# A change to a kernel

A Trainium2 kernel in raw Bass. Each change is traced through the code before it is run; then its result is given, and at the end why.

## The inputs

From the reference program:

~~~python
kernel_name = 'mk_xattn_ffn_d4_seqx_r8_f1ecb8'
~~~

The reference program's inputs, by name, type and shape:

~~~text
x: float32 [16, 64, 512]
ctx_4096: float32 [16, 64, 512]
L0_xattn_Wq: float32 [64, 64]
L0_xattn_bq: float32 [64]
L0_xattn_Wk: float32 [64, 64]
L0_xattn_bk: float32 [64]
L0_xattn_Wv: float32 [64, 64]
L0_xattn_bv: float32 [64]
L0_xattn_Wo: float32 [64, 64]
L0_xattn_bo: float32 [64]
L0_ffn_w_gate: float32 [256, 512]
L0_ffn_s_wgate: float32 [256]
L0_ffn_w_up: float32 [256, 512]
L0_ffn_s_wup: float32 [256]
L0_ffn_w_down: float32 [512, 256]
L0_ffn_s_wdown: float32 [512]
L0_ffn_inv_gate: float32 [512]
L0_ffn_inv_up: float32 [512]
L0_ffn_inv_inter: float32 [256]
L1_xattn_Wq: float32 [512, 4096]
L1_xattn_Wk: float32 [512, 1024]
L1_xattn_Wv: float32 [512, 1024]
L1_xattn_Wo: float32 [4096, 512]
L1_xattn_q_norm_w: float32 [128]
L1_xattn_k_norm_w: float32 [128]
L1_ffn_weight: float32 [512, 512]
L1_ffn_bias: float32 [512]
L2_xattn_Wq: float32 [512, 512]
L2_xattn_Wk: float32 [512, 128]
L2_xattn_Wv: float32 [512, 128]
L2_xattn_Wo: float32 [512, 512]
L2_ffn_A: float32 [64, 16, 512]
L2_ffn_B: float32 [64, 512, 16]
L2_ffn_Wr: float32 [64, 512]
L3_xattn_Wq: float32 [1536, 512]
L3_xattn_Wk: float32 [384, 512]
L3_xattn_Wv: float32 [384, 512]
L3_xattn_Wo: float32 [512, 1536]
L3_ffn_weight_q3: int32 [8192, 32]
L3_ffn_weight_ranges: float16 [8192, 2]
L3_ffn_bias: float16 [512]
~~~

## The kernel

This version passes the check below. Parts that the changes do not touch are left out, as marked.

~~~python
from contextlib import ExitStack
import numpy as np
import concourse.bass as bass
from concourse import mybir
F32 = mybir.dt.float32
F32R = mybir.dt.float32r
BF16 = mybir.dt.bfloat16
F16 = mybir.dt.float16
I32 = mybir.dt.int32
ALU = mybir.AluOpType
ACT = mybir.ActivationFunctionType
AX = mybir.AxisListType.X
ADD, SUB, MUL, MAX, MIN = ALU.add, ALU.subtract, ALU.mult, ALU.max, ALU.min
NT = 8
# ... lines 15 to 19 left out
def view(ap, offset, dims):
    return bass.AP(tensor=ap.tensor, offset=ap.offset + offset, ap=[list(ap.ap[0])] + [list(d) for d in dims])
# ... lines 22 to 25 left out
def pipeline(starts, stages, first=()):
    at = {s: i for i, s in enumerate(starts)}
    ks = sorted(reversed(range(len(stages))), key=lambda k: stages[k][0] not in first)
# ... lines 29 to 40 left out
def stage_order():
    order = []
    def run(steps, *pipes):
        n = 0
        while steps is None or n < steps:
            for k, p in enumerate(pipes):
                got = next(p, None)
# ... lines 48 to 50 left out
                else:
                    order.extend(got)
            n += 1
    def together(stages, *sides):
        for k in range(len(stages) + 1):
            for side, at in sides:
                if at == k:
                    run(1, side)
            if k < len(stages) and stages[k] is not None:
                order.append(stages[k])
    def unit_steps(n, stages):
        for step in range(n + max(late for _, late in stages)):
            yield [(name, step - late) if 0 <= step - late < n else None for name, late in stages]
    def batch_steps(n, stages):
        for step in range(n + max(late for _, late, _ in stages)):
            yield [(name, on(step - late)) for name, late, on in stages
                   if 0 <= step - late < n and on(step - late) is not None]
    def odd(u):
# ... lines 69 to 76 stand in the diff
    l1 = [("l1_q", 0), ("l1_b", 1), ("l1_t", 2), ("l1_k", 0), ("l1_s", 1), ("l1_n", 0), ("l1_z", 1), ("l1_v", 2),
          ("l1_d", 3)]
    f1 = ["f1_stats", "f1_norm", "f1_quant", "f1_wait", "f1_turn", "f1_mm", "l2_stats", "l2_rows", "l2_turn"]
    ffn1 = pipeline([3 * t for t in range(NT)], [(s, None if s == "f1_wait" else every) for s in f1])
    l2_kv = pipeline(range(4), [("l2_kv", every)])
# ... lines 82 to 90 left out
    f3 = ["f3_stats", "f3_rows", "f3_turn", "f3_wait", "f3_mm"]
    ffn3 = pipeline([2 * t + 1 for t in range(NT)], [(s, None if s == "f3_wait" else every) for s in f3])
    order.append(("begin", 0))
    att0, att1 = unit_steps(4 * NT, l0), unit_steps(8 * NT, l1)
    for step in range(4 * NT + 4):
# ... lines 96 to 105 stand in the diff
            order.append(("l0_bias", 0))
# ... lines 107 to 113 stand in the diff
    order.append(("l1_load", 0))
    for _ in range(4):
        together(next(att1), (ffn0, 3), (ffn0, 6), (ffn0, 9))
    order.append(("f1_begin", 0))
    for step, stages in enumerate(att1, 7):
        sides = {64: [(l2_kv, 0)], 65: [(l2_kv, 0), (l2_kv, 3)], 66: [(l2_kv, 0)]}.get(step, [])
        if step < 59:
            together(stages)
        elif step == 59:
            together(stages, (ffn1, 9))
        else:
            together(stages, *sides, (ffn1, 4), (ffn1, 8), (ffn1, 9))
    order.append(("l2_begin", 0))
    for step in range(16 + 6):
        for name, i in next(pipe2):
            if name == "ffn1":
                for k in range(3):
                    if step == 0 and k != 1:
                        order.extend([("l2_q", k), ("l2_q", k + 1)])
                    if step == 1 and k == 0:
                        order.append(("l2_q", 4))
                    run(1, ffn1)
            elif name == "l2_q":
                order.extend((name, j) for j in i)
            else:
                order.append((name, i))
        if 3 <= step < 7:
            order.extend(("f2_split", j) for j in range(2 * step - 6, 2 * step - 4))
        if step == 7:
            order.append(("f2_begin", 0))
        if step == 13:
            order.append(("l3_load", 0))
    order.append(("l3_begin", 0))
    for step, stages in enumerate(pipe2):
        turns = [s for s in stages if s[0] == "l3_turn"]
        order.extend([s for s in stages if s not in turns] + kv.get(step, []) + turns)
        if step == 1:
            order.append(("l3_first", 0))
    order.extend(("l3_q", j) for j in range(4))
    order.append(("l3_main", 0))
    order.extend([("l3_q", 4), ("l3_q", 5), ("l3_keys", 3)])
    for step, stages in enumerate(att3):
# ... lines 156 to 159 left out
        if step < 27:
            together(stages)
        else:
            together(stages, (ffn3, 2), (ffn3, len(stages)))
    run(None, ffn3)
    order.append(("end", 0))
    for t in range(NT):
        k = order.index(("f0_turn", t)) + 1
        k += [s for s, _ in order[k:]].index("l0_weigh" if t < NT - 2 else "l1_k") + 1
        order.insert(k, ("f0_turn_u", t))
# ... lines 170 to 259 left out
        self.bank, self.n = bank, n
# ... lines 261 to 269 left out
PSUM = psum_table()
def layer_norms():
    stats, rows = {}, {}
    for stage, i in ORDER:
        if stage == "l0_norm" and i % 4 == 0:
            stats["l0", i // 4] = len(stats)
        elif stage.endswith("_stats"):
            stats[stage[:2], i] = len(stats)
        if stage == "l0_rows" and i % 4 == 0:
            rows["l0", i // 4] = len(rows)
        elif stage in ("f0_norm", "f1_norm") or stage.endswith("_rows") and stage != "l0_rows":
# ... lines 281 to 289 left out
class Gate:
    def __init__(self, e, own):
        self.e, self.own, self.n, self.met = e, own, 0, {}
    def wait_ge(self, sem, value):
        if value > self.met.get(sem.name, 0):
            self.e.wait_ge(sem, value)
            self.met[sem.name] = value
    def mark(self, ins):
        self.n += 1
        ins.then_inc(self.own, 1)
class PoolGate(Gate):
    def __init__(self, e, own):
        super().__init__(e, own)
# ... lines 303 to 309 left out
def build_program(nc, d, out):
    ctx = ExitStack()
    with ctx:
        def sb(name, shape, dt=F32):
            return ctx.enter_context(nc.sbuf_tensor(name, shape, dt))
        def sem(name):
            return ctx.enter_context(nc.semaphore(name))
        S = Signals()
        full = [sem(f"bank{b}_full") for b in range(8)]
        free = [sem(f"bank{b}_free") for b in range(8)]
        for use in PSUM.values():
            use.full, use.free = full[use.bank], free[use.bank]
        S.dve, S.act, S.pool = sem("dve_step"), sem("act_step"), sem("pool_step")
        S.mv, S.rstd, S.xn, S.xa = sem("ln_stats"), sem("ln_rstd"), sem("ln_rows"), sem("ln_rows_act")
        S.zero, S.zp, S.two = sem("dve_constants"), sem("pool_constants"), sem("l0_wo_masked")
        S.cp, S.qx, S.band = sem("l0_windows"), sem("l0_q_masked"), sem("l0_band")
        S.exp0, S.rc0, S.pn0 = sem("l0_exp"), sem("l0_reciprocal"), sem("l0_probs")
        S.mg, S.qs, S.qg, S.qu = sem("f0_smoothed"), sem("f0_step"), sem("f0_q_gate"), sem("f0_q_up")
        S.sg, S.sx, S.it, S.mi, S.qi = (sem("f0_gate"), sem("f0_exp"), sem("f0_inter"), sem("f0_inter_smoothed"),
                                        sem("f0_q_inter"))
        S.f0h, S.f0l = sem("f0_high"), sem("f0_low")
        S.x0f, S.cth, S.ctl = sem("f0_x"), sem("ctx_high"), sem("ctx_low")
        S.xh, S.ss, S.v, S.rr = sem("x_high"), sem("l1_squares"), sem("l1_v"), sem("l1_rms")
        S.wkh, S.wkl, S.w2h, S.w2l = sem("w1_high"), sem("w1_low"), sem("w2kv_high"), sem("w2kv_low")
        S.w3h, S.w3l, S.w3kh, S.w3kl = sem("w3_high"), sem("w3_low"), sem("w3kv_high"), sem("w3kv_low")
        S.f3h, S.f3l = sem("f3_high"), sem("f3_low")
        S.wo3h, S.wo3l, S.oh3 = sem("wo3_high"), sem("wo3_low"), sem("l3_out_high")
        S.wqh, S.wql, S.woh, S.wol = sem("wq_high"), sem("wq_low"), sem("wo_high"), sem("wo_low")
        S.m, S.r, S.pn, S.oh = sem("att_max"), sem("att_reciprocal"), sem("att_probs"), sem("att_out_high")
        S.f2h, S.f2l = sem("f2_high"), sem("f2_low")
        S.mx4, S.xb = sem("mxfp4"), sem("x_bias")
        S.kx, S.m2, S.r2, S.p2 = sem("l2_k_masked"), sem("l2_max"), sem("l2_reciprocal"), sem("l2_probs")
        S.e2 = sem("l2_exp")
        S.vx = sem("l2_v_zero")
        S.nm, S.g2, S.w3f = sem("f2_max"), sem("f2_exp"), sem("f3_weight")
# ... lines 345 to 348 left out
        D.w0, D.pad, D.band, D.wo = sem("d_w0"), sem("d_pad"), sem("d_band"), sem("d_wo0")
# ... lines 350 to 357 left out
        def bank(use):
            return banks[use.bank // 2][:, 512 * (use.bank % 2):512 * (use.bank % 2) + 512]
# ... lines 360 to 372 left out
        CXf = [sb(n, [128, 8192])[:, :] for n in ("CXhf", "CXlf")]
        cT, LT = CXf[1], CXf[0]
# ... lines 375 to 413 left out
            def al(n, dt=F32):
                k = n if dt in (F32, I32) else (n + 1) // 2
                a = big[:, pos[0]:pos[0] + k]
                pos[0] += k
                assert pos[0] <= hi <= BIG, (pos[0], hi)
                return a if dt == F32 else a.bitcast(dt)
            return al
        def slots(al, n, size, dt=F32):
            return [al(size, dt) for _ in range(n)]
# ... lines 423 to 426 left out
        def x_tiles(part, c, t, n):
            return view(part, c * 2048 + t * 256 + 64, [[256, n], [1, 128]])
        def x_tile(part, t):
            return view(part, t * 256 + 64, [[2048, 4], [1, 128]])
        def f0_high(k, c, n=1):
            return view((CXh, CXl)[k], c * 2048 + (NT - 2) * 256 + 64, ([[2048, n]] if n > 1 else []) + [[256, 2], [1, 128]])
        def f0_parts(j):
            if j < 4:
                k, c = divmod(j, 2)
                x, y = [w[:, 512 * c:512 * c + 512].rearrange("p (c t n) -> p c t n", c=2, t=2) for w in (wgu[k], (wgl, wul)[k])]
                return x, f0_high(k, 2 * c, 2), y
            c = slice(0, 512) if j == 4 else slice(512, 768)
# ... lines 439 to 445 left out
        def f2_parts(j):
            c = slice(512 * j, 512 * j + 512)
# ... lines 448 to 450 left out
        def ctx_rows(part, c, half):
            return view(part, c * 2048 + half * 1024, [[256, 4], [192, 2], [1, 64]])
        def three(xh, xl, yh, yl):
            return (xh, yh), (xh, yl), (xl, yh)
        def q2_rows(b, rp):
            lo = (b % 2 * 2 + rp) * 2048 + b // 2 * 256 + 64
            return CXf[1][:, lo:lo + 128]
# ... lines 458 to 476 stand in the diff
        s0 = slots(al, 6, 12)
        g0, u0, e0, it0 = al(256), al(256), al(256), al(256, BF16)
        mg, mgp = al(1), al(1)
        xi0 = e0
        al = carve(R0 + 22792, RW)
# ... lines 482 to 484 left out
        al = carve(RW, BIG)
        wq1, w1 = al(2048), al(1024)
        wo1 = [big[:, R1 + 2048:R1 + 4096]] + [big[:, RF:RF + 2048]] * 7
        al = carve(R0, R1)
        sq, ss, rr = slots(al, 2, 128), slots(al, 2, 8), slots(al, 2, 8)
        m1, z1, r1 = slots(al, 2, 4), slots(al, 2, 4), slots(al, 2, 4)
        qn, kn, v1 = slots(al, 2, 512), slots(al, 2, 256), slots(al, 4, 256)
        QT, KT, E1, PT1 = slots(al, 2, 512), slots(al, 2, 256), slots(al, 2, 512), slots(al, 2, 512)
        al = carve(RF + 2048, R0 + 27288)
# ... lines 494 to 496 left out
        am4, s4 = slots(al, 2, 16), slots(al, 2, 16)
        e4, r4, q4, xT4 = al(512), al(512), slots(al, 2, 512, BF16), slots(al, 2, 512, BF16)
        al = carve(RW, BIG)
        w2q, w2kv = al(2048).rearrange("p (c r n) -> p c r n", c=4, r=4), al(1024)
        al = carve(RF, RF + 8)
        km = al(4)
        al = carve(R0, R0 + 9784)
        KX, VXa, sm = slots(al, 2, 256), al(640), slots(al, 6, 512)
        VX = [VXa[:, 128 * k:128 * k + 128] for k in range(5)]
        PT2, O2 = slots(al, 2, 1024), slots(al, 2, 512)
        m2, z2, r2 = slots(al, 4, 8), slots(al, 2, 8), slots(al, 2, 8)
        al = carve(R0 + 12384, R0 + 17504)
        w2o = al(2048).rearrange("p (r n) -> p r n", r=4)
        K2, V2 = al(1024), al(2048)
        al = carve(R0 + 9784, R0 + 12384)
        s5, s51, s52 = slots(al, 2, 64), slots(al, 2, 64), slots(al, 2, 64)
        m51, m52, nm, g5 = slots(al, 2, 8), slots(al, 2, 8), slots(al, 2, 2), slots(al, 2, 64)
        hg, hT = al(1024), al(1024)
        wr = quarters(big[:, R0 + 19040:R0 + 19296])
        al = carve(RF + 8, RW)
        wa = al(4096)
        wb = al(4096).rearrange("p (j n) -> p j n", j=8)
        al = carve(R0, R0 + 8192)
# ... lines 520 to 524 left out
        al = carve(R0 + 28256, RW)
        m3, z3, r3 = slots(al, 2, 4), slots(al, 2, 4), slots(al, 2, 4)
        al = carve(RW, BIG)
        E3, PT3 = slots(al, 2, 512), [al(512), big[:, R0 + 11832:R0 + 12344]]
# ... lines 529 to 531 left out
        mn, mx = [x.bitcast(F16) for x in CXf]
# ... lines 533 to 554 left out
        def xn_user(kind, t):
            if kind == "l0":
                return PSUM["l0_qk", 4 * t, "q"]
# ... lines 558 to 570 left out
        def tensor_program(pe):
# ... lines 572 to 595 left out
            def l0_bias(_):
                p = PSUM["l0_bias", 0, "bo"]
                on.wait_ge(D.wo, 16)
                pe.matmul(bank(p)[:, 0:1], wob, bv0, start=True, stop=True).then_inc(p.full, 1)
            def l0_qk(u):
                t, g = divmod(u, 4)
# ... lines 602 to 604 left out
                p = PSUM["l0_qk", u, "q"]
                on.wait_ge(D.w0, 16)
                rows_made(on, "l0", t)
                on.wait_ge(p.free, p.n)
                pe.matmul(bank(p), wq0, xn[:, XN["l0", t] % 2, :], start=True, stop=True).then_inc(p.full, 1)
                p = PSUM["l0_qk", u, "k"]
# ... lines 611 to 647 stand in the diff
                on.wait_ge(D.ident, 16)
                on.wait_ge(p.free, p.n)
                for i in range(4):
                    a = pe.transpose(bank(p)[:, i * 128:i * 128 + 128], em[u % 3][:, i * 128:i * 128 + 128], ident[:, :])
                a.then_inc(p.full, 1)
            def l0_weigh(u):
                pT, pv = PSUM["l0_turn", u, "T"], PSUM["l0_project", u, "v"]
                on.wait_ge(pT.free, pT.n + 1)
                on.wait_ge(pv.free, pv.n + 1)
# ... lines 657 to 668 stand in the diff
            def l0_out(u):
                for k in range(2):
                    pa = PSUM["l0_weigh", u, k]
                    on.wait_ge(pa.free, pa.n + 1)
# ... lines 673 to 681 stand in the diff
                turn_ints(PSUM["f0_turn", t, "g"], xg0, 4)
            def f0_turn_u(t):
                on.wait_ge(S.qu, t + 1)
                turn_ints(PSUM["f0_turn_u", t, "u"], xu0, 4)
            def f0_gate(t):
# ... lines 687 to 689 left out
                for k, (turned, q, lo) in enumerate(((PSUM["f0_turn", t, "g"], qgT, wgl), (PSUM["f0_turn_u", t, "u"], quT, wul))):
                    on.wait_ge(turned.free, turned.n + 1)
                    for c in range(4):
                        x = q[:, c * 128:c * 128 + 128]
                        pe.matmul(bank(p)[:, 256 * k:256 * k + 256], x, f0_high(k, c), start=(c == 0), stop=False,
                                  skip_group_check=True)
                        a = pe.matmul(bank(p)[:, 256 * k:256 * k + 256], x, lo[:, c * 256:c * 256 + 256],
                                      start=False, stop=(c == 3), skip_group_check=True)
# ... lines 698 to 701 left out
            def f0_down(t):
# ... lines 703 to 707 left out
                pe.matmul(bank(p), x0, wdh[:, 0:512], start=True, stop=False, skip_group_check=True)
                pe.matmul(bank(p), x0, wdl[:, 0:512], start=False, stop=False, skip_group_check=True)
                pe.matmul(bank(p)[:, 0:256], x1, wdh[:, 512:768], start=False, stop=False, skip_group_check=True)
                pe.matmul(bank(p)[:, 0:256], x1, wdl[:, 512:768], start=False, stop=True, skip_group_check=True)
                pe.matmul(bank(p)[:, 256:512], x1.bitcast(F32), wd[:, 768:1024], start=False, stop=True,
                          skip_group_check=True).then_inc(p.full, 1)
            def l1_q(i):
                h, t = divmod(i, NT)
# ... lines 716 to 726 left out
            def l1_k(i):
                h, t = divmod(i, NT)
# ... lines 729 to 731 left out
                for s in range(2):
                    n = 0
                    for c in range(4):
                        on.wait_ge(S.wkl, 2 * h + c // 2 + 1)
                        for x, y in three(CXh, CXl, wkh, wkl):
                            a = pe.matmul(bank(p)[:, s * 256:s * 256 + 256], kv_rows(x, c, 2 * t + s),
                                          y[:, 256 * c:256 * c + 256], start=(n == 0), stop=(n == 11),
                                          skip_group_check=True)
# ... lines 740 to 841 left out
            def l2_s(b):
# ... lines 843 to 845 left out
                halves = [PSUM["l2_s", b, k] for k in range(2)]
# ... lines 847 to 952 left out
            def l3_q(j):
# ... lines 954 to 958 left out
                for n in range(9 * part, 9 * part + 9):
                    k, m = divmod(n, 12)
# ... lines 961 to 969 left out
            def l3_a(i):
                h, t = divmod(i, NT)
# ... lines 972 to 980 left out
                for s in range(2):
                    for k in range(2):
                        c0 = (2 * (t % 4) + s) * 256 + k * 128
                        a = pe.matmul(bank(p)[:, (2 * s + k) * 128:(2 * s + k) * 128 + 128],
                                      Q3[i // 4 % 2][0:96, c0:c0 + 128], k3_rows(2 * t + s, h, 1, slice(0, 96)),
                                      start=(s + k == 0), stop=True, skip_group_check=True)
# ... lines 987 to 989 left out
            def l3_v(i):
                h, t = divmod(i, NT)
# ... lines 992 to 1000 left out
            def f3_mm(t):
# ... lines 1002 to 1006 left out
                for x, y in three(CXh, CXl, w3fh, w3fl):
                    if n == 8:
                        lt_ready("f3", t)
                    for c in range(4):
                        a = pe.matmul(bank(p), x_rows(x, c, t), y[:, 512 * c:512 * c + 512],
# ... lines 1012 to 1018 stand in the diff
                      f2_a=f2_a, f2_h=f2_h, f2_b=f2_b, f2_o=f2_o, l3_keys=l3_keys, l3_values=l3_values, l3_q=l3_q, l3_a=l3_a, l3_t=l3_t,
                      l3_v=l3_v, l3_c=l3_c, f3_mm=f3_mm)
            for stage, i in ORDER:
                if stage in do:
                    do[stage](i)
                elif stage in ("l1_turn", "l2_turn", "f2_turn", "l3_turn", "f3_turn"):
                    turn(stage[:2], i)
        def vector_program(v):
            on = Gate(v, S.dve)
            def x_ready(kind, t):
                if kind == "l0":
# ... lines 1030 to 1032 left out
                else:
                    use = {"f0": ("l0_out", 4 * t + 3, "o"), "f1": ("l1_d", 56 + t, "p"), "l2": ("f1_mm", t, "p"),
# ... lines 1035 to 1105 left out
            def begin(_):
                for k in range(2):
                    v.memset(view(CPt[k], 0, [[520, 2], [1, 8]]), 0.0).then_inc(S.zero, 1)
                v.memset(bandb, 0.0).then_inc(S.zero, 1)
                for k in range(2):
                    for edge in (0, 520):
                        v.memset(view(Kbd[k], edge, [[560, 2], [1, 8]]), 0.0).then_inc(S.zero, 1)
                v.memset(mg, -MAGIC).then_inc(S.zero, 1)
                v.memset(mgp, MAGIC).then_inc(S.zero, 1)
            def l0_bias(_):
# ... lines 1116 to 1119 left out
                v.tensor_tensor(bo0, bo_raw, bank(p)[:, 0:1], ADD).then_inc(p.free, 1)
            def l0_norm(u):
                if u % 4 == 0:
                    stats("l0", u // 4)
            def l0_rows(u):
                if u % 4 == 0:
                    rows("l0", u // 4)
            def l0_scores(u):
                p = PSUM["l0_scores", u, "S"]
                s3, p3 = [x.rearrange("p (g k) -> p g k", k=32) for x in (em[u % 3], bank(p))]
                on.wait_ge(p.full, p.n + 1)
                on.mark(v.tensor_reduce(mx0[u % 2], p3, AX, MAX))
                if u >= 3:
                    turned = PSUM["l0_turn", u - 3, "T"]
                    on.wait_ge(turned.full, turned.n + 1)
                on.wait_ge(S.dve, on.n)
                v.tensor_tensor(s3, p3, bc(mx0[u % 2], 32), SUB).then_inc(p.free, 1)
            def l0_sum(u):
# ... lines 1138 to 1142 left out
            def l0_out(u):
                t, g = divmod(u, 4)
                p, x = PSUM["l0_out", u, "o"], X[:, t, g * 128:g * 128 + 128]
                bo = PSUM["l0_bias", 0, "bo"]
                on.wait_ge(bo.free, bo.n + 1)
# ... lines 1148 to 1406 left out
            do = dict(begin=begin, l0_bias=l0_bias, l0_norm=l0_norm, l0_rows=l0_rows, l0_scores=l0_scores, l0_sum=l0_sum,
                      l0_out=l0_out, f0_split=f0_split, f0_quant=f0_quant, f0_quant_u=f0_quant_u, f0_gate=f0_gate,
# ... lines 1409 to 1412 left out
            for stage, i in ORDER:
                if stage in do:
                    do[stage](i)
# ... lines 1416 to 1421 left out
                elif stage in ("l0_rows", "l1_rows", "f3_rows"):
                    rows(stage[:2], i)
        def scalar_program(a):
            on = Gate(a, S.act)
            def turn(kind, t):
# ... lines 1427 to 1430 left out
                if kind == "f2":
                    a.copy(whole_rows(t), quarters(bank(p)))
                if (kind, t) in SPLIT:
                    a.copy(x_tile(CXh, t), quarters(bank(p))).then_inc(S.xh, 1)
                else:
                    a.copy(x_tile(LT, t), quarters(bank(p))).then_inc(p.free, 1)
# ... lines 1437 to 1443 left out
            def high_parts(hi, raw, n, loaded, n_loaded, high):
                on.wait_ge(loaded, n_loaded)
                for j in range(n):
                    c = slice(512 * j, 512 * j + 512)
                    a.copy(hi[:, c], raw[:, c]).then_inc(high, 1)
            def begin(_):
                a.dma_start(w0, d["w0"]).then_inc(D.w0, 16)
                for r in 0, 64:
                    a.dma_start(band[r:r + 16], d["band"]).then_inc(D.band, 16)
                a.dma_start(pad[0:16], d["pad"]).then_inc(D.pad, 16)
                a.dma_start(wo_raw, d["wo0"]).then_inc(D.wo, 16)
                on.wait_ge(D.band, 32)
                on.wait_ge(S.zero, 3)
                for r in 0, 64:
# ... lines 1458 to 1464 stand in the diff
                p = PSUM["l0_project", u, "v"]
                on.wait_ge(p.full, p.n + 1)
                if u >= 4:
                    w = PSUM["l0_weigh", u - 4, 1]
                    on.wait_ge(w.full, w.n + 1)
                a.copy(VW[u % 4], bank(p)).then_inc(p.free, 1)
            def l0_qk(u):
                t, g = divmod(u, 4)
                if g:
                    return
                p, k = PSUM["l0_qk", u, "q"], PSUM["l0_qk", u, "k"]
                on.wait_ge(p.full, p.n + 1)
                on.wait_ge(D.w0, 16)
                on.wait_ge(S.qx, 4 * (t - 1))
# ... lines 1479 to 1481 left out
                if t >= 2:
                    s = PSUM["l0_scores", 4 * t - 5, "S"]
                    on.wait_ge(s.full, s.n + 1)
                for s in range(2):
                    y = a.activation(K0[t % 2][:, s, 8:520], bank(k), ACT.Identity, bias=bk0[:, s:s + 1],
                                     scale=own[:, s:s + 1])
                y.then_inc(k.free, 1)
            def l0_scores(u):
                p = PSUM["l0_scores", u, "S"]
                on.wait_ge(p.free, p.n + 1)
                a.activation(em[u % 3], em[u % 3], ACT.Exp, scale=8 ** -0.5).then_inc(S.exp0, 1)
            def l0_turn(u):
                p = PSUM["l0_turn", u, "T"]
                on.wait_ge(p.full, p.n + 1)
                if u >= 2:
                    w = PSUM["l0_weigh", u - 2, 1]
                    on.wait_ge(w.full, w.n + 1)
                a.copy(PT0[u % 2], bank(p)).then_inc(p.free, 1)
            def l0_weigh(u):
                if u >= 2:
                    o = PSUM["l0_out", u - 2, "o"]
                    on.wait_ge(o.full, o.n + 1)
# ... lines 1504 to 1510 stand in the diff
                    on.wait_ge(D.ct, 128)
                    a.copy(ctx_rows(CXh, c, half), ctx_rows(cT, c, half)).then_inc(S.cth, 1)
            def to_steps(x, rr_, n, done):
                on.wait_ge(S.qs, n)
                on.wait_ge(S.zero, 9)
                a.activation(x, x, ACT.Identity, bias=mgp, scale=rr_).then_inc(done, 1)
            def f0_split(j):
                x, hi, _ = f0_parts(j)
                on.wait_ge(D.f0, 144)
                a.copy(hi, x).then_inc(S.f0h, 1)
# ... lines 1521 to 1546 left out
            def l1_begin(_):
                read = PSUM["l0_scores", 4 * NT - 1, "S"]
# ... lines 1549 to 1552 left out
            def squares(i, p, first, width):
                on.wait_ge(p.full, p.n + 1)
                for j in range(4 if first == 0 else 2):
                    if first + j or i >= 2:
                        on.wait_ge(S.act, on.n)
                    y = a.activation(sq[i % 2], bank(p)[:, j * width:j * width + 128], ACT.Square,
                                     accum_out=ss[i % 2][:, first + j:first + j + 1])
                    if first + j < 5:
                        on.mark(y)
                return y
            def l1_q(i):
                h, t = divmod(i, NT)
# ... lines 1565 to 1605 left out
            def turn_probs(p, pt, weighed):
# ... lines 1607 to 1609 left out
                a.copy(pt, bank(p)).then_inc(p.free, 1)
# ... lines 1611 to 1626 left out
            def copy_bf16(p, dst):
                on.wait_ge(p.full, p.n + 1)
                a.copy(dst, quarters(bank(p).bitcast(BF16)[:, 0:512])).then_inc(p.free, 1)
# ... lines 1630 to 1685 left out
            def f2_split(j):
# ... lines 1687 to 1689 left out
                a.copy(hi, x).then_inc(S.f2h, 1)
# ... lines 1691 to 1696 left out
            def f2_b(t):
# ... lines 1698 to 1700 left out
                for n in range(2):
                    p = PSUM["f2_b", t, n]
                    on.wait_ge(p.full, p.n + 1)
                    a.copy(hT[:, n * 512:n * 512 + 512], bank(p)).then_inc(p.free, 1)
# ... lines 1705 to 1752 left out
            def l3_c(i):
# ... lines 1754 to 1758 left out
                if 22 <= i < 26:
# ... lines 1760 to 1762 left out
                    a.copy(w3fh[:, 512 * j:512 * j + 512], w3f[:, 512 * j:512 * j + 512]).then_inc(S.f3h, 1)
            do = dict(begin=begin, l0_bias=l0_bias, l0_qk=l0_qk, l0_project=l0_project, l0_scores=l0_scores, l0_turn=l0_turn,
                      l0_weigh=l0_weigh, f0_split=f0_split, f0_quant=f0_quant, f0_quant_u=f0_quant_u, f0_quant2=f0_quant2, f0_turn=f0_turn, f0_turn_u=f0_turn_u, f0_gate=f0_gate, f0_turn2=f0_turn2, l0_ctx=l0_ctx, l1_begin=l1_begin, l1_keys=l1_keys, l1_q=l1_q, l1_k=l1_k,
# ... lines 1766 to 1775 left out
        def pool_program(g):
# ... lines 1777 to 1799 left out
            def l0_bias(_):
                g.dma_start(qw, d["qw"]).then_inc(D.nw, 16)
                g.dma_start(kw, d["kw"]).then_inc(D.nw, 16)
            def l0_norm(u):
# ... lines 1804 to 1807 left out
                C_ = CP[u % 3]
# ... lines 1809 to 1814 left out
                for s in range(2):
                    on.wait_ge(*on.last)
                    g.tensor_copy(view(C_[64 * s:64 * s + 64], s * 32, [[128, 4], [64, 2], [1, 32]]),
                                  view(cn[64 * s:64 * s + 64], k * 128, [[32, 4], [16, 2], [1, 32]])).then_inc(*on.to(S.cp))
            def l0_mask(u):
# ... lines 1820 to 1827 left out
                g.tensor_tensor(
# ... lines 1829 to 1831 left out
                    hm.unsqueeze(1).unsqueeze(3).broadcast_to([128, 8, 4, 16]), MUL).then_inc(*on.to(S.qx))
            def l0_sum(u):
# ... lines 1834 to 1863 left out
            def l0_ctx(u):
# ... lines 1865 to 1949 left out
            do = dict(begin=begin, l0_bias=l0_bias, l0_norm=l0_norm, l0_mask=l0_mask, l0_sum=l0_sum, l0_ctx=l0_ctx, f0_norm=f0_norm,
# ... lines 1951 to 1957 left out
        def sync_program(s):
# ... lines 1959 to 1984 left out
            def l0_norm(u):
# ... lines 1986 to 1989 left out
                on.wait_ge(S.cp, 8 * t)
# ... lines 1991 to 2077 left out
            def l3_c(i):
                h, t = divmod(i, NT)
# ... lines 2080 to 2082 left out
                j, part = divmod(i - 2, 4)
# ... lines 2084 to 2102 left out
            do = dict(begin=begin, l0_norm=l0_norm, l1_begin=l1_begin, l1_keys=l1_keys, l1_load=l1_load, l1_k=l1_k, l1_d=l1_d, f1_begin=f1_begin,
                      l2_begin=l2_begin, f2_begin=f2_begin, l3_load=l3_load, l3_first=l3_first, l3_keys=l3_keys, l3_main=l3_main,
                      l3_q=l3_q, l3_v=l3_v, l3_c=l3_c, end=end)
            for stage, i in ORDER:
                if stage in do:
                    do[stage](i)
# ... lines 2109 to 2115 left out
def host_layout(i):
    c = np.ascontiguousarray
    m = {}
    x, ctx = i["x"], i["ctx_4096"]
    m["x"] = x.reshape(8, 128, 512)
    m["cn"] = c(ctx.reshape(8, 128, 512).transpose(1, 0, 2))
    m["cT"] = c(ctx.reshape(8, 2, 64, 4, 128).transpose(4, 3, 1, 0, 2))
    m["ident"] = np.eye(128, dtype=np.float32)
    def diag(w):
        z = np.zeros((128, 128), np.float32)
# ... lines 2126 to 2139 stand in the diff
        m["pad"][b, 128 + 64 + 32 * b + 24:128 + 64 + 32 * b + 32] = -1.0
        m["pad"][b, 256:384] = np.where(order // 64 == b, np.tile(i["L0_xattn_bv"], 2)[order], 0.0)
    def rep(a, dt=np.float32):
        return np.tile(np.asarray(a)[None, :], (128, 1))
    def rows(w, k):
        return c(w.reshape(k, 128, -1).transpose(1, 0, 2))
    m["wg"] = rows(i["L0_ffn_w_gate"].T, 4).reshape(128, 1024)
    m["wu"] = rows(i["L0_ffn_w_up"].T, 4).reshape(128, 1024)
    m["wd"] = rows(i["L0_ffn_w_down"].T, 2).reshape(128, 1024)
# ... lines 2149 to 2151 left out
    w1 = np.zeros((8, 128, 5120), np.float32)
    for h in range(8):
        a = np.concatenate([i["L1_xattn_Wk"][:, h * 128:h * 128 + 128], i["L1_xattn_Wv"][:, h * 128:h * 128 + 128]], 1)
        w1[h, :, :2048] = rows(i["L1_xattn_Wq"][:, h * 512:h * 512 + 512], 4).reshape(128, 2048)
        w1[h, :, 2048:3072] = rows(a, 4).reshape(128, 1024)
        w1[h, :, 3072:] = rows(i["L1_xattn_Wo"][h * 512:h * 512 + 512], 4).reshape(128, 2048)
# ... lines 2158 to 2162 left out
    m["w2q"] = c(rows(i["L2_xattn_Wq"], 4).reshape(128, 4, 8, 4, 16).transpose(0, 1, 3, 2, 4))
    m["w2q"] = m["w2q"].reshape(128, 4, 4, 128)
    m["w2kv"] = rows(np.concatenate([i["L2_xattn_Wk"], i["L2_xattn_Wv"]], 1), 4).reshape(128, 1024)
    m["w2o"] = c(i["L2_xattn_Wo"].reshape(8, 4, 16, 512).transpose(0, 2, 1, 3).reshape(128, 4, 512))
    g = np.arange(128) // 16
    m["km"] = (g[:, None] % 4 == np.arange(4)[None, :]).astype(np.float32)
    m["wr"] = rows(i["L2_ffn_Wr"].T, 4).reshape(128, 256)
    m["wa"] = rows(i["L2_ffn_A"].reshape(1024, 512).T, 4).reshape(128, 4096)
    m["wb"] = rows(i["L2_ffn_B"].transpose(0, 2, 1).reshape(1024, 512), 8)
    packed = np.concatenate([np.r_[96 * k:96 * k + 96, 288 + 32 * k:320 + 32 * k] for k in range(3)])
    m["w3kv"] = np.concatenate([rows(i["L3_xattn_Wk"][packed].T, 4).reshape(128, 1536),
                                rows(i["L3_xattn_Wv"].T, 4).reshape(128, 1536)], 1)
    w3 = np.zeros((4, 128, 3072), np.float32)
    for h in range(4):
        w3[h, :, :1536] = rows(i["L3_xattn_Wq"][h * 384 + packed].T, 4).reshape(128, 1536)
        w3[h, :, 1536:] = rows(i["L3_xattn_Wo"][:, h * 384 + packed].T, 3).reshape(128, 1536)
    m["w3"] = w3
    m["q3"] = rows(i["L3_ffn_weight_q3"].reshape(512, 512).T, 4).reshape(128, 2048)
    rg = i["L3_ffn_weight_ranges"].reshape(512, 16, 2)
    for k, n in (("mn", 0), ("mx", 1)):
        m[k] = rows(np.repeat(rg[:, :, n].T, 32, axis=0), 4).reshape(128, 4, 2, 2, 128).transpose(0, 1, 3, 2, 4)
    m["b3"] = rep(i["L3_ffn_bias"])
    q, k = np.arange(16)[:, None], np.arange(32)[None, :]
    inside = np.where((k >= q) & (k <= q + 15), 0.0, NEG)
    m["band"] = np.concatenate([p[None, :] % 16 == q, np.tile(inside, 16)], 1).astype(np.float32)
    return m
def kernel(**inputs):
    import concourse.bacc as bacc
    from concourse.bass_utils import run_bass_kernel_spmd
    arrays = {k: np.ascontiguousarray(v) for k, v in host_layout({k: np.asarray(v) for k, v in inputs.items()}).items()}
# ... lines 2193 to 2199 left out
~~~

## The check

Each version is built for the chip and then run in the instruction-level simulator with its race detector on. The run must end, and the outputs must be finite and agree with the reference within bounds. A version can fail by a data race, a semaphore race, a deadlock, NaN or inf, wrong values, a read of memory that it has not written, or a refusal by the build. The simulator fills memory that was never written with NaN and refuses most reads of bytes that still belong to an earlier tile.

## Change 1, to the kernel above

~~~diff
--- before.py
+++ after.py
@@ -69,8 +69,8 @@
         return u // 2 if u % 2 else None
     def queries_at(u):
         return [u + 3] if 2 <= u < 13 else None
-    l0 = [("l0_mask", 2), ("l0_rows", 1), ("l0_out", 7), ("l0_sum", 4), ("l0_ctx", 7), ("l0_weigh", 6), ("l0_turn", 5),
-          ("l0_scores", 3), ("l0_project", 2), ("l0_norm", 0), ("l0_qk", 1)]
+    l0 = [("l0_mask", 2), ("l0_rows", 1), ("l0_out", 7), ("l0_sum", 4), ("l0_ctx", 7), ("l0_weigh", 6), ("l0_half", 3),
+          ("l0_turn", 5), ("l0_second", 3), ("l0_scores", 3), ("l0_project", 2), ("l0_norm", 0), ("l0_qk", 1)]
     f0 = ["f0_stats", "f0_norm", "f0_quant", "f0_quant_u", "f0_turn", "f0_gate", "f0_silu", "f0_quant2", "f0_turn2",
           "f0_down", "l1_stats", "l1_rows", "l1_turn"]
     ffn0 = pipeline([8 * t + 21 for t in range(NT)], [(s, every) for s in f0])
@@ -96,10 +96,10 @@
         if step == 4 * NT + 1:
             order.append(("l1_keys", 0))
         if step == 4 * NT + 3:
-            together(next(att0), (ffn0, 7), (ffn0, 9))
+            together(next(att0), (ffn0, 9), (ffn0, 11))
             order.insert(order.index(("f0_down", 5)) + 1, ("l1_begin", 0))
         else:
-            together(next(att0), (ffn0, 7), (ffn0, 9))
+            together(next(att0), (ffn0, 9), (ffn0, 11))
         if 6 <= step < 9:
             order.extend([("f0_split", 2 * step - 12), ("f0_split", 2 * step - 11)])
         if step == 5:
@@ -107,7 +107,7 @@
     late = iter(())
     for step in range(3):
         first, second = next(att0), next(att1)
-        together(first[:7], (late, 6), (ffn0, 7))
+        together(first[:9], (late, 7), (ffn0, 9))
         if step == 0:
             late = iter([[second.pop(5)]])
         together(second, (ffn0, 1))
@@ -458,19 +458,19 @@
         al = carve(R0, R0 + 6456)
         Kbd, qs, em, PT0 = slots(al, 2, 2 * 560), slots(al, 2, 512), slots(al, 3, 512), slots(al, 2, 512)
         K0 = [b.rearrange("p (b n) -> p b n", b=2) for b in Kbd]
-        wo0 = al(4 * 128).rearrange("p (h n) -> p h n", h=4)
+        wo0 = al(2 * 128).rearrange("p (h n) -> p h n", h=2)
         bo0 = al(1)
         mx0, su0, rc0 = slots(al, 2, 16), slots(al, 2, 16), slots(al, 2, 16)
         al = carve(R1, R1 + 6144)
-        Qx, VW, AV = slots(al, 2, 512), slots(al, 4, 512), slots(al, 2, 512)
+        Qx, VW, AV = slots(al, 2, 512), slots(al, 4, 512), slots(al, 2, 256)
         al = carve(R1 + 6144, R1 + 10240)
         CPt, CP = slots(al, 2, 528), slots(al, 3, 512)
         w0 = al(393)
         wq0, wk0, wv0 = w0[:, 0:128], w0[:, 128:256], w0[:, 256:384]
         bq0, bk0, hm, own = w0[:, 384:385], w0[:, 385:387], w0[:, 387:391], w0[:, 391:393]
         pad, bandb = al(384), al(640, BF16)
-        wo_raw, band = CXf[0][:, 64:198], CXf[0][:, 2048:2688]
-        wob, bv0, hmo, bo_raw = wo_raw[:, 0:128], wo_raw[:, 128:129], wo_raw[:, 129:133], wo_raw[:, 133:134]
+        wo_raw, band = CXf[0][:, 64:196], CXf[0][:, 2048:2688]
+        wob, bv0, hmo, bo_raw = wo_raw[:, 0:128], wo_raw[:, 128:129], wo_raw[:, 129:131], wo_raw[:, 131:132]
         al = carve(RF, R0 + 22788)
         xb0, xg0, xu0 = al(512, BF16), al(512), al(512)
         al(1024)
@@ -611,37 +611,68 @@
                 on.wait_ge(d_cn, n_cn)
                 on.wait_ge(p.free, p.n)
                 pe.matmul(bank(p), wk0, cn[:, 8:520], start=True, stop=True).then_inc(p.full, 1)
+            halves = slice(0, 64), slice(64, 128)
+            def pad_values(u):
+                g, p = u % 4, PSUM["l0_project", u, "v"]
+                return pe.matmul(bank(p)[:, g * 128:g * 128 + 128], pad[0:16, g // 3 * 128:g // 3 * 128 + 128],
+                                 pad[0:16, 256:384], start=False, stop=True, skip_group_check=True)
+            def values(u, k, rows_, keys, first):
+                n = rows_ * 8
+                return pe.matmul(view(bank(PSUM["l0_project", u, "v"])[halves[keys]], k * 128 + n, [[16, 8], [1, 8]]),
+                                 CP[u % 3][halves[rows_], k * 128 + keys * 64:k * 128 + keys * 64 + 64],
+                                 view(wv0[halves[rows_]], n, [[16, 8], [1, 8]]), start=first, stop=True,
+                                 skip_group_check=True)
+            def scores(u, i, rows_, out_):
+                t, g = divmod(u, 4)
+                return pe.matmul(bank(PSUM["l0_scores", u, "S"])[halves[out_], i * 64:i * 64 + 64],
+                                 Qx[u % 2][halves[rows_], i * 64:i * 64 + 64],
+                                 view(K0[t % 2][halves[rows_]], (8 * g + i) * 16, [[560, 2], [1, 32]]), start=False,
+                                 stop=True, skip_group_check=True)
             def l0_project(u):
-                t, g = divmod(u, 4)
+                if u:
+                    return
                 on.wait_ge(D.w0, 16)
                 on.wait_ge(D.pad, 16)
                 p = PSUM["l0_project", u, "v"]
-                C_ = CP[u % 3]
                 on.wait_ge(S.cp, 2 * u + 2)
                 on.wait_ge(p.free, p.n)
                 for k in range(4):
-                    a = pe.matmul(bank(p)[:, k * 128:k * 128 + 128], C_[:, k * 128:k * 128 + 128], wv0,
-                                  start=(k == 0), stop=True, skip_group_check=True)
-                if g in (0, 3):
-                    a = pe.matmul(bank(p)[:, g * 128:g * 128 + 128], pad[0:16, g // 3 * 128:g // 3 * 128 + 128],
-                                  pad[0:16, 256:384], start=False, stop=True, skip_group_check=True)
-                a.then_inc(p.full, 1)
-            def l0_scores(u):
+                    pe.matmul(bank(p)[:, k * 128:k * 128 + 128], CP[u % 3][:, k * 128:k * 128 + 128], wv0,
+                              start=(k == 0), stop=True, skip_group_check=True)
+                pad_values(u).then_inc(p.full, 1)
+            def l0_half(u):
                 t, g = divmod(u, 4)
                 p, k = PSUM["l0_scores", u, "S"], PSUM["l0_qk", 4 * t, "k"]
                 on.wait_ge(S.qx, u + 1)
                 on.wait_ge(k.free, k.n + 1)
                 on.wait_ge(S.band, 2)
                 on.wait_ge(p.free, p.n)
-                halves = slice(0, 64), slice(64, 128)
                 for r in halves:
                     pe.matmul(bank(p)[r], bandb[r, 0:64], bandb[r, 128:640], start=True, stop=False, skip_group_check=True)
-                for i in range(8):
-                    for r in halves:
-                        a = pe.matmul(bank(p)[r, i * 64:i * 64 + 64], Qx[u % 2][r, i * 64:i * 64 + 64],
-                                      view(K0[t % 2][r], (8 * g + i) * 16, [[560, 2], [1, 32]]), start=False,
-                                      stop=True, skip_group_check=True)
-                a.then_inc(p.full, 1)
+                if u + 1 < 4 * NT:
+                    v = PSUM["l0_project", u + 1, "v"]
+                    on.wait_ge(S.cp, 2 * u + 4)
+                    on.wait_ge(v.free, v.n)
+                for i in range(4):
+                    for r in range(2):
+                        scores(u, i, r, r)
+                    for r in range(2):
+                        if u + 1 < 4 * NT:
+                            values(u + 1, i, r, 1 - r, i == 0)
+            def l0_second(u):
+                p = PSUM["l0_scores", u, "S"]
+                for i in range(4):
+                    for r in range(2):
+                        a = scores(u, 4 + i, r, 1 - r)
+                    if i == 3:
+                        a.then_inc(p.full, 1)
+                    for r in range(2):
+                        if u + 1 < 4 * NT:
+                            a = values(u + 1, i, r, r, False)
+                if u + 1 < 4 * NT:
+                    if (u + 1) % 4 in (0, 3):
+                        a = pad_values(u + 1)
+                    a.then_inc(PSUM["l0_project", u + 1, "v"].full, 1)
             def l0_turn(u):
                 p = PSUM["l0_turn", u, "T"]
                 on.wait_ge(S.pn0, u + 1)
@@ -657,12 +688,12 @@
                 p0, p1 = PSUM["l0_weigh", u, 0], PSUM["l0_weigh", u, 1]
                 on.wait_ge(p0.free, p0.n)
                 on.wait_ge(p1.free, p1.n)
-                halves = slice(0, 64), slice(64, 128)
                 for j in range(4):
                     for p, r in zip((p0, p1), halves):
-                        for c in halves:
-                            k = slice(j * 128 + c.start, j * 128 + c.stop)
-                            a = pe.matmul(bank(p)[c, j * 64:j * 64 + 64], VW[u % 4][r, k], PT0[u % 2][r, k],
+                        for h in range(4):
+                            c = j * 128 + 32 * ((h + j // 2 * 2) % 4)
+                            a = pe.matmul(bank(p)[32 * h:32 * h + 32, j * 32:j * 32 + 32],
+                                          VW[u % 4][r, j * 128 + 32 * h:j * 128 + 32 * h + 32], PT0[u % 2][r, c:c + 32],
                                           start=(j == 0), stop=True, skip_group_check=True)
                         if j == 3:
                             a.then_inc(p.full, 1)
@@ -673,9 +704,9 @@
                 on.wait_ge(S.two, 1)
                 p = PSUM["l0_out", u, "o"]
                 on.wait_ge(p.free, p.n)
-                for h in range(4):
+                for h in range(2):
                     a = pe.matmul(bank(p)[:, 0:128], wo0[:, h, :],
-                                  view(AV[u % 2], h * 16, [[64, 4], [256, 2], [1, 16]]), start=(h == 0), stop=(h == 3))
+                                  view(AV[u % 2], h * 16, [[32, 4], [128, 2], [1, 16]]), start=(h == 0), stop=(h == 1))
                 a.then_inc(p.full, 1)
             def f0_turn(t):
                 on.wait_ge(S.qg, t + 1)
@@ -1012,7 +1043,7 @@
                                       start=(n == 0), stop=(n == 11))
                         n += 1
                 a.then_inc(p.full, 1)
-            do = dict(l0_bias=l0_bias, l0_qk=l0_qk, l0_project=l0_project, l0_scores=l0_scores, l0_turn=l0_turn,
+            do = dict(l0_bias=l0_bias, l0_qk=l0_qk, l0_project=l0_project, l0_half=l0_half, l0_second=l0_second, l0_turn=l0_turn,
                       l0_weigh=l0_weigh, l0_out=l0_out, f0_turn=f0_turn, f0_turn_u=f0_turn_u, f0_gate=f0_gate, f0_turn2=f0_turn2, f0_down=f0_down,
                       l1_q=l1_q, l1_k=l1_k, l1_b=l1_b, l1_s=l1_s, l1_t=l1_t, l1_v=l1_v, l1_d=l1_d, f1_turn=f1_turn, f1_mm=f1_mm,
                       l2_kv=l2_kv, l2_q=l2_q, l2_a=l2_a, l2_s=l2_s, l2_t=l2_t, l2_v=l2_v, l2_c=l2_c,
@@ -1458,7 +1489,7 @@
                     a.copy(bandb[r:r + 16], band[r:r + 16]).then_inc(S.band, 1)
             def l0_bias(_):
                 on.wait_ge(D.wo, 16)
-                for h in range(4):
+                for h in range(2):
                     y = a.activation(wo0[:, h, :], wob, ACT.Copy, scale=hmo[:, h:h + 1])
                 y.then_inc(S.two, 1)
             def l0_project(u):
@@ -1504,7 +1535,7 @@
                 for h in range(2):
                     p = PSUM["l0_weigh", u, h]
                     on.wait_ge(p.full, p.n + 1)
-                    a.copy(AV[u % 2][:, h * 256:h * 256 + 256], bank(p)[:, 0:256]).then_inc(p.free, 1)
+                    a.copy(AV[u % 2][:, h * 128:h * 128 + 128], bank(p)[:, 0:128]).then_inc(p.free, 1)
             def l0_ctx(u):
                 if 8 <= u < 16:
                     c, half = divmod(u - 8, 2)
@@ -2126,14 +2157,15 @@
         z[:64, :64] = w
         z[64:, 64:] = w
         return z
-    order = np.arange(128).reshape(2, 2, 32).transpose(1, 0, 2).reshape(128)
+    order = np.arange(128).reshape(2, 8, 8).transpose(1, 0, 2).reshape(128)
     p = np.arange(128)
     bq, bk, bv, bo = [np.tile(i[f"L0_xattn_b{n}"], 2)[:, None] for n in "qkvo"]
-    heads = ((p[:, None] % 32) // 8 == np.arange(4)[None, :]).astype(np.float32)
-    own = (p[:, None] // 32 % 2 == np.arange(2)[None, :]).astype(np.float32)
+    heads = ((p[:, None] % 64) // 16 == np.arange(4)[None, :]).astype(np.float32)
+    own = (p[:, None] // 8 % 2 == np.arange(2)[None, :]).astype(np.float32)
     m["w0"] = np.concatenate([diag(i["L0_xattn_Wq"].T)[:, order], diag(i["L0_xattn_Wk"].T)[:, order],
                               diag(i["L0_xattn_Wv"].T)[:, order], bq[order], np.where(own > 0, bk[order], 0), heads, own], 1)
-    m["wo0"] = np.concatenate([diag(i["L0_xattn_Wo"].T)[order], bv[order], heads, bo], 1)
+    pairs = (p[:, None] // 16 % 2 == np.arange(2)[None, :]).astype(np.float32)
+    m["wo0"] = np.concatenate([diag(i["L0_xattn_Wo"].T)[order], bv[order], pairs, bo], 1)
     m["pad"] = np.zeros((16, 384), np.float32)
     for b in range(2):
         m["pad"][b, 32 * b:32 * b + 8] = -1.0
~~~

### Trace

1. The diff, hunk by hunk.
 - `l0` list: `l0_half` (late 3) and `l0_second` (late 3) surround `l0_turn`.
 - `together` indices: 7/9 become 9/11, `first[:7]` becomes `first[:9]`, `late` moves from 6 to 7.
 - Carves: `wo0` 4 to 2 blocks, `AV` 512 to 256 words, `wo_raw` 134 to 132 columns.
 - PE: `l0_project` runs only for u=0. `l0_half` and `l0_second` interleave scores of u (bank S) with values of u+1 (bank v).
 - `l0_weigh`: 32-column tiles. `l0_out`: two matmuls. PE `do` updated.
 - ACT: `l0_bias` 2 copies, `l0_weigh` copies 128 columns per bank.
 - Host: new `order`, `heads`, `own`, `pairs`.

2. Schedule. The two inserted names come before old index 7 (`l0_scores`), which is now 9, and old index 9 (`l0_norm`) is now 11. `first[:9]` still ends with the turn and the (now None) second. In the tail, step 36 gives half 33, so None. `late` before index 7 still precedes `l0_turn`. The stage indices agree.

3. Host order. `reshape(2, 8, 8).transpose(1, 0, 2)` gives position p = 16e + 8b + d, channel 64b + 8e + d. `own` = p//8%2 = b. `heads` = (p%64)//16 = e%4. `pairs` = p//16%2 = e%2. `m["pad"]` uses `order // 64 == b`, still the group. `wo0` rows use the same order. These agree.

4. Scores. `scores(u, i, r, r)` for i 0..3 puts heads 0–3 in rows 0–63. For i 4..7, `scores(u, 4 + i, r, 1 - r)` puts heads 0–3 in rows 64–127. The band seed `bandb[r, 0:64]` depends on p%16 only, so the swap does not disturb it. Max and subtraction are per row and group of 32 keys. Each seed covers all 512 columns of its half with `start=True`, and later writes accumulate. All 8 windows by 2 row halves are issued, 16 as before.

5. Values. Does each V element get written once? `rows_` selects input channels 64·rows_ and output columns 16e + 8·rows_ + d; `keys` selects the 64 keys. Half issues (0→1),(1→0), second (0→0),(1→1), for k=0..3: all 16 pieces. The omitted cross-group parts were zero because `diag` is block diagonal. Only k=0 in half has `start=True`, once for each output half, on separate quadrants. The PSUM page's rule (bits per quadrant and addressed column) lets second's columns overwrite with clear bits. The pad matmul then finds set bits and adds. No stale value remains.

6. Weigh. After the turn, block j holds i=2j and 2j+1, partitions (i2, b, key), columns score rows. Channels 32h..32h+31 are heads 2h,2h+1. For j=0,1 the columns are 32h; for j=2,3 they are 32·((h+2)%4). At h=0, j=2: columns 64–95 of the block, where heads 0,1 sit after the swap. At h=3, j=3: columns 32–63, heads 6,7. Right. Each h has its own quadrant and its `start=(j == 0)` clears only that one. Columns j·32 reach 128, matching `bank(p)[:, 0:128]`.

7. Out. `AV` is i2·128 + j·32 + e2·16 + q. The view `[[32, 4], [128, 2], [1, 16]]` at h·16 yields (2j+i2)·16+q, and `pairs` keeps the rows with e%2=h. ACT builds both blocks before `S.two`. Width of `m["wo0"]`: 128+1+2+1=132, equal to 64:196. The DRAM declarations are left out.

8. Aliases. From R0, `wo0` now ends at 5824+256=6080, and `bo0` to `rc0` run to 6177. In layer 1 the last `PT1` slot is 5944–6456, which already held `bo0` through `rc0` at 6336–6433. No buffer moves onto a new user. In R1, `AV` shrinks from 3072–4096 to 3072–3584, still inside the range of `wo1[0]`.

9. Semaphores. v for unit 1 needs `S.cp` ≥ 4 at half(0), step 3; `l0_norm(1)` ran at step 1. Middle: half(10) at step 13 needs 24, norm(11) at step 11. Last values: half(30) for 31. half(31) skips them. `p.full` fires once, on `scores(u, 7, 1, 0)`; v.full once, on the last value or pad matmul. The TensorE page has matmuls completing in program order, so both cover the preceding pieces. `v.free` before half(u+1) comes from ACT's copy one step earlier, and `S.free` from an earlier DVE `l0_scores`. DVE's own wait there, turn(u-3), is at step u+2, earlier still. No cycle among these.

10. Could bank numbering make a cycle? PE now uses S and v before `l0_turn` and before the `(ffn0, 9)` stage, while `ORDER` still names `l0_scores` and `l0_project` later. If `psum_table` shared S or v with the turn or an f0 use in that interval, `wait_ge(p.free, p.n)` could wait for a later PE instruction. The table is left out, so this stays open without a finding.

11. Row tiles. In half, the (0→0),(1→1) pieces write different quadrants of S, and (0→1),(1→0) different ones of v. In second, the row tile of each quadrant changes. From u=2 on, `l0_turn`, a full-row transpose, stands between. For u=0 and 1 (steps 3 and 4) turn is absent: scores(1→1) of half precedes scores(0→1) of second with two value matmuls between. Likewise `pad_values` on rows 0–15 follows values(1→1) on rows 64–127 into v. The PSUM page warns that different row tiles writing one bank and quadrant at once collide. Writes on one PE queue start and end in order, but that does not exclude overlap. This is a possible conflict on silicon. Whether the simulator's detector models overlap between two PE row tiles is not shown, and executed in order the sums are correct.

12. Legality. K=64 operands start at partitions 0 or 64, outputs at 0, 64 or 32h; all are 32-aligned. Stationary and moving operands share rows: `CP` with `wv0`, `Qx` with `K0`, `VW` with `PT0`. Strided fp32 PSUM output is allowed.

13. Weighing. Layout, coverage, accumulation bits and counts close. The open points are the unseen bank table (deadlock) and row-tile overlap (conflict), neither certain. The riskiest new access is the swapped second half of the scores, closed in value by `c = j * 128 + 32 * ((h + j // 2 * 2) % 4)`. The forecast is a pass.

Verdict before the run: it passes the check (chance of passing: 70 in 100).

### Result

The version failed with a data race.

~~~text
PsumBankConflict: PSUM bank conflict (core 0): PE WRITE(pb0) and the earlier PE WRITE(pb0) both use PSUM bank 0, partitions 64-95, and nothing orders them: the earlier instruction is PE instruction #23 and engine PE is only synchronized with PE instructions through #7. PSUM collision: two Tensor Engine matmuls from different row tiles (stationary operands at SBUF partitions 64 and 0, tiling mode 64x64) write the same PSUM bank quadrant (partitions 64-127 and 64-127) without ordering. The PE array runs different row tiles of one tiling mode concurrently; on trn2 this is NRT error 1004 (PSUM_COLLISION) at 4 or more fp32 columns per matmul and silently wrong sums at 1-2 columns.
Prior Instruction I-84 :  PE Matmult out=[dt.float32@pb0_set+65728:[[1024, 64], [1, 64]]] in=[dt.float32@big_set+2012720:[[31448, 64], [560, 2], [1, 32]], dt.float32@big_set+2020088:[[31448, 64], [1, 64]]] start_tensor_calc=False stop_tensor_calc=True tile_size=(64, 64) tile_position=(64, 64) 
Current Instruction I-87 :  PE Matmult out=[dt.float32@pb0_set+65792:[[1024, 64], [1, 64]]] in=[dt.float32@big_set+64:[[31448, 64], [560, 2], [1, 32]], dt.float32@big_set+7480:[[31448, 64], [1, 64]]] start_tensor_calc=False stop_tensor_calc=True tile_size=(64, 64) tile_position=(0, 64) 
~~~

## Trying a fix

Step 11 found this. I-84 is `scores(0, 3, 1, 1)`, stationary at partition 64; I-87 is `scores(0, 4, 0, 1)`, stationary at 0. Both write partitions 64-127 of bank 0. `l0_second` must wait for `l0_half`'s last matmul, which also covers the crossed `values` writes.

~~~diff
--- before.py
+++ after.py
@@ -342,4 +342,5 @@
         S.e2 = sem("l2_exp")
         S.vx = sem("l2_v_zero")
+        S.half0 = sem("l0_half_done")
         S.nm, S.g2, S.w3f = sem("f2_max"), sem("f2_exp"), sem("f3_weight")
         D = Signals()
@@ -656,9 +657,11 @@
                 for i in range(4):
                     for r in range(2):
-                        scores(u, i, r, r)
+                        a = scores(u, i, r, r)
                     for r in range(2):
                         if u + 1 < 4 * NT:
-                            values(u + 1, i, r, 1 - r, i == 0)
+                            a = values(u + 1, i, r, 1 - r, i == 0)
+                a.then_inc(S.half0, 1)
             def l0_second(u):
+                on.wait_ge(S.half0, u + 1)
                 p = PSUM["l0_scores", u, "S"]
                 for i in range(4):
~~~

Each half raises `S.half0` once on its last matmul, so the second half of unit u waits for u + 1 with all earlier writes done; the next increment follows that wait in the queue. No cycle arises. Within each half every quadrant of a bank keeps one row tile. Remaining risks are one more semaphore, `pad_values` with 16 rows after 64-row tiles, likely another tiling mode, the unseen bank table, and wrong values that the conflict hid. Chance of passing: 77 in 100.

The patched version passed the check.

The run confirms that one wait per unit on `S.half0` closes the reported conflict without a deadlock or wrong values; the patched version was not run on a chip. The patch cures the reported fault and gives up overlap between the end of `l0_half` and `l0_second`. "Within each half every quadrant of a bank keeps one row tile" is false where `l0_second` ends in `pad_values`: rows 0–15 follow rows 64–127 into the values bank, still without a wait.

## Why change 1 failed

The rule is in the Trainium skill's PSUM page: two row tiles of one tiling mode must not write one bank and quadrant at the same time. Disjoint columns and PE queue order do not prevent that.

A chip can meet this fault too: the page measured an error at four or more fp32 columns, and these matmuls write 64. Before the change every score took its rows and its output from the same `r`, so its quadrants kept one row tile, and the `wv0` products used all 128 rows.

The trace in hindsight. Step 11 found the exact pair and then set it aside as "Whether the simulator's detector models overlap between two PE row tiles is not shown". The PSUM page it cited gives the rule with a measured error, and the printed queue held no wait between the two, so this was a fault on the path from u = 0, not an open point. "Executed in order the sums are correct" holds, but it settles nothing about overlap: by the TensorE page, matmuls on different row tiles can run concurrently, with starts about 4 ns apart.

The remark that from u = 2 on `l0_turn` stands between names no protection by semaphore: its wait on `S.pn0` concerns an older unit. Whether the full-row transposes alone keep the tiles apart was not run.

Step 11 also named `pad_values` after `values(1→1)`. The patched version still has that pair with no wait, and it passed. Its 16-row, 128-column matmul is likely in another tiling mode; the cited measurement covers one mode only, so the chip's answer stays open. Step 13 ranked the unseen bank table beside a fault that the printed lines show.

To carry over. When a change splits matmuls into row tiles, list for each PSUM bank and quadrant the stationary start partitions of successive writers; where they change within a tiling mode, look for a wait on the earlier matmul's completion, because PE queue order is not enough.
